# A change to a kernel

A Trainium2 kernel in Tile for eight cores. Each change is traced through the code before it is run; then its result is given, and at the end why.

## The inputs

From the reference program:

~~~python
kernel_name = 'mk_seq_postln_d1_jaxref_r4_a7640d'
_drawn_inputs = setup_float32
def setup_float32(seed: int=0):
    np.random.seed(seed)
    _w = jnp.asarray
    def _L0_attn_setup():
        import jax, jax.numpy as jnp
        import numpy as np
        B, S, D, H = (2, 512, 512, 16)
        HD = D // H
        key = jax.random.key(0)
        kx, kq, kk, kv, ko = jax.random.split(key, 5)
        scale = 1.0 / np.sqrt(D)
        return {'x': jax.random.normal(kx, (B, S, D), dtype=jnp.float32), 'wq': jax.random.normal(kq, (D, D), dtype=jnp.float32) * scale, 'wk': jax.random.normal(kk, (D, D), dtype=jnp.float32) * scale, 'wv': jax.random.normal(kv, (D, D), dtype=jnp.float32) * scale, 'wo': jax.random.normal(ko, (D, D), dtype=jnp.float32) * scale}
    _L0_attn_in = _L0_attn_setup()
    def _L0_ffn_setup():
        import jax, jax.numpy as jnp
        import numpy as np
        RANK = 64
        SCALING = 1.0 / RANK
        TEMPERATURE = 1.0
        key = jax.random.key(0)
        k_x, k_a, k_b, k_w = jax.random.split(key, 4)
        B_, S, D = (4, 512, 512)
        E, R, O = (8, RANK, 512)
        x = jax.random.normal(k_x, (B_, S, D), dtype=jnp.float32)
        A = jax.random.normal(k_a, (E, R, D), dtype=jnp.float32) * (1.0 / np.sqrt(D))
        Bw = jax.random.normal(k_b, (E, O, R), dtype=jnp.float32) * 0.02
        Wr = jax.random.normal(k_w, (E, D), dtype=jnp.float32) * (1.0 / np.sqrt(D))
        br = jnp.zeros((E,), dtype=jnp.float32)
        return {'x': x, 'A': A, 'B': Bw, 'Wr': Wr, 'br': br}
    _L0_ffn_in = _L0_ffn_setup()
    _d = {'L0_attn_x': _L0_attn_in['x'], 'L0_attn_wq': _L0_attn_in['wq'], 'L0_attn_wk': _L0_attn_in['wk'], 'L0_attn_wv': _L0_attn_in['wv'], 'L0_attn_wo': _L0_attn_in['wo'], 'L0_ffn_A': _L0_ffn_in['A'], 'L0_ffn_B': _L0_ffn_in['B'], 'L0_ffn_Wr': _L0_ffn_in['Wr'], 'L0_ffn_br': _L0_ffn_in['br']}
    _x0 = _d['L0_attn_x']
    _d['L0_attn_x'] = jax.random.normal(jax.random.fold_in(jax.random.key(0), 1), (4, 1024, 512), dtype=_x0.dtype)
    del _x0
    return _d
def setup_float32(seed=0):
    import zlib
    import numpy as np
    out = dict(_drawn_inputs(seed))
    spreads = {'L0_ffn_br': (0.0, 0.8)}
    factors = {'L0_ffn_A': 8.0, 'L0_ffn_B': 8.0, 'L0_ffn_Wr': 8.0}
    for name, (base, spread) in spreads.items():
        noise = np.random.default_rng([zlib.crc32(name.encode()), seed]).standard_normal(out[name].shape)
        drawn = base * np.exp(spread * noise) if base else spread * noise
        out[name] = jnp.asarray(drawn.astype(out[name].dtype))
    for name, factor in factors.items():
        out[name] = (out[name] * factor).astype(out[name].dtype)
    return out
def setup_inputs():
    return {k: jnp.asarray(v).astype(jnp.bfloat16) for k, v in setup_float32(0).items()}
~~~

## The kernel

This version passes the check below.

~~~python
import concourse.bass as bass
import concourse.tile as tile
from concourse import mybir
from concourse.masks import make_identity
from concourse.replica_groups import get_cc_xor_peer_info
BF = mybir.dt.bfloat16
F32 = mybir.dt.float32
U32 = mybir.dt.uint32
ACT = mybir.ActivationFunctionType
OP = mybir.AluOpType
GROUP = [list(range(8))]
NQT = 4
SHIFT = 56.0
Z_MIN, Z_MAX = 1e-25, 1e36
ARMS = 128
PBUFS = 28
PRIO_PV = (40, 40, 42, 30)
PRIO_POST = (41, 41.5, 43)
LAT = 0.19
def input_shard_spec():
    return {
        "L0_attn_wo": ("hbm", ("core_a", "core_b")),
        "L0_ffn_A": ("hbm", None, ("core_a", "core_b")),
        "L0_ffn_B": (("core_a", "core_b"), "hbm", None),
    }
def kernel(tc, ins, outs):
    from contextlib import ExitStack
    with ExitStack() as ctx:
        Kernel(tc, ins, outs, ctx).run()
class Op:
    def __init__(self, eng, dur, fn, deps, prio, pool, n, rel):
        self.eng, self.dur, self.fn, self.prio = eng, dur, fn, prio
        self.deps = [(d, LAT) if isinstance(d, Op) else d for d in deps if d is not None]
        self.pool, self.n, self.rel = pool, n, rel
        self.end = None
class Plan:
    def __init__(self):
        self.ops, self.seq = [], 0
    def op(self, eng, dur, fn, deps=(), prio=100, pool=None, n=1, rel=()):
        o = Op(eng, dur, fn, deps, prio, pool, n, rel)
        o.idx = len(self.ops)
        self.ops.append(o)
        return o
    def run(self, bufs, scores, exps, idle, start=0.0):
        free = {}
        allocs = {p: [] for p in bufs}
        todo = list(self.ops)
        is_score = {o: k for k, o in enumerate(scores)}
        nxt = 0
        while todo:
            best, ready = None, []
            while nxt < len(scores) and scores[nxt].end is not None:
                nxt += 1
            for o in todo:
                t = max(free.get(o.eng, start), start)
                ok = True
                for d, lat in o.deps:
                    if d.end is None:
                        ok = False
                        break
                    t = max(t, d.end + (lat if d.eng != o.eng else 0.0 if o.eng == "P" else 0.1))
                if not ok:
                    continue
                if o.pool:
                    al, nb = allocs[o.pool], bufs[o.pool]
                    for j in range(o.n):
                        i = len(al) + j - nb
                        if i >= 0:
                            r = al[i]
                            if r is None or r.end is None:
                                ok = False
                                break
                            t = max(t, r.end + LAT)
                    if not ok:
                        continue
                if o.eng == "P" and o not in is_score and 1 <= nxt < len(scores):
                    k = nxt
                    e0 = exps[k - 1][0]
                    if e0.end is not None:
                        due = e0.end
                    else:
                        pend = [e for q in exps[:k] for e in q if e.end is None]
                        due = free.get("A", start) + 0.91 * (pend.index(e0) + 1)
                        if scores[k - 1].end is not None:
                            due = max(due, scores[k - 1].end + 0.91)
                    if all(d.end is not None for d, _ in scores[k].deps if d is not e0 and d.eng != "A"):
                        if t + o.dur > due + 0.22 and t >= due - 0.9:
                            t = max(t, due + 0.01) + 0.35
                key = (t, o.prio, o.idx)
                if nxt >= len(scores):
                    ready.append((t, o))
                if best is None or key < best[0]:
                    best = (key, o)
            assert best is not None, "nothing can run"
            (t, _, _), o = best
            if nxt >= len(scores) and o.eng in "PV" and o.prio > 20:
                for t2, c in ready:
                    if c.eng == o.eng and c.prio <= 20 and t2 < t + o.dur - 0.05 and (best[0][2] == o.idx or t2 < t):
                        t, o = t2, c
                        break
            if o.eng == "P":
                gap = t - free.get("P", start)
                if nxt >= len(scores):
                    idle(int((gap - 0.1) / 0.33), True)
                elif nxt > 0 and gap > 0.3:
                    al, nb = allocs["m"], bufs["m"]
                    if all(r is not None and r.end is not None and r.end + LAT < t - gap for r in al[-nb:]):
                        idle(int((gap - 0.1) / 0.14), False)
            o.start, o.end = t, t + o.dur
            free[o.eng] = o.end
            if o.pool:
                al = allocs[o.pool]
                for j in range(o.n):
                    al.append(o.rel_ops[j])
            todo.remove(o)
            o.fn()
        return max(o.end for o in self.ops)
class Kernel:
    def __init__(self, tc, ins, outs, ctx):
        self.tc, self.nc, self.ins, self.out = tc, tc.nc, ins, outs[0]
        self.per = ctx.enter_context(tc.sbuf_pool(name="per", bufs=1))
        self.wk = ctx.enter_context(tc.sbuf_pool(name="wk", bufs=2))
        self.pp = ctx.enter_context(tc.sbuf_pool(name="pp", bufs=PBUFS))
        self.ps = ctx.enter_context(tc.psum_pool(name="ps", bufs=3))
        self.pm = ctx.enter_context(tc.psum_pool(name="pm", bufs=2))
        self.plan = Plan()
        self.t = {}
    def load(self):
        nc, per, ins = self.nc, self.per, self.ins
        x = ins["L0_attn_x"]
        w = {n: ins["L0_attn_" + n][:, :].rearrange("(t p) d -> p t d", p=128) for n in ("wq", "wk", "wv")}
        self.xs = per.tile([128, 4, 512], BF, name="xs")
        self.wraw = {n: per.tile([128, 2, 512], BF, name="raw" + n) for n in ("wq", "wk")}
        self.rraw = per.tile([128, 4, 128], BF, name="rraw")
        E = mybir.EngineType
        for arm in self.tc.SwitchCoreId([E.SP, E.Activation], n=ARMS):
            b, h = arm.logical % 8 // 2, arm.logical % 2
            xv = x[b, h * 512 : h * 512 + 512, :].rearrange("(t p) d -> p t d", p=128)
            j, ic = arm.logical % 2, arm.logical % 8 // 2
            cols = slice(ic * 128, ic * 128 + 128)
            nc.sync.dma_start(out=self.xs[:, 0, :], in_=xv[:, 0, :])
            nc.scalar.dma_start(out=self.xs[:, 1, :], in_=xv[:, 1, :])
            nc.sync.dma_start(out=self.wraw["wk"][:, 0, :], in_=w["wk"][:, 0, :])
            nc.scalar.dma_start(out=self.wraw["wq"][:, 0, :], in_=w["wq"][:, 0, :])
            nc.sync.dma_start(out=self.xs[:, 2:4, :], in_=xv[:, 2:4, :])
            for n in ("wk", "wq"):
                nc.sync.dma_start(out=self.wraw[n][:, 1, :], in_=w[n][:, 1, :])
            nc.sync.dma_start(out=self.rraw[:, 0:2, :], in_=w["wv"][:, 2 * j : 2 * j + 2, cols])
            for m, n in ((2, "wk"), (3, "wq")):
                nc.sync.dma_start(out=self.rraw[:, m, :], in_=w[n][:, 2 + j, cols])
        self.zero = per.tile([128, 512], BF, name="zero")
        nc.vector.memset(self.zero[:], 0.0)
        self.ident = per.tile([128, 128], BF, name="ident")
        make_identity(nc, self.ident[:])
        self.lraw = per.tile([128, 3, 2, 128], BF, name="lraw")
        nc.sync.dma_start(out=self.lraw[:, 0], in_=ins["L0_attn_wo"][:, :].rearrange("(t p) j -> p t j", p=128))
        nc.sync.dma_start(out=self.lraw[:, 1], in_=ins["L0_ffn_A"][:, :, :].rearrange("e r d -> (e r) d").rearrange("(t p) j -> p t j", p=128))
        for e in range(2):
            nc.sync.dma_start(out=self.lraw[:, 2, :, e * 64 : e * 64 + 64], in_=ins["L0_ffn_B"][e, :, :].rearrange("(t p) r -> p t r", p=128))
        self.wrs = per.tile([8, 512], BF, name="wrs")
        nc.sync.dma_start(out=self.wrs[:], in_=ins["L0_ffn_Wr"][:, :])
        self.brow = per.tile([1, 8], BF, name="brow")
        nc.sync.dma_start(out=self.brow[:], in_=ins["L0_ffn_br"][:].rearrange("(a e) -> a e", a=1))
        self.br = per.tile([128, 8], BF, name="br")
        nc.sync.dma_start(out=self.br[:], in_=ins["L0_ffn_br"][:].partition_broadcast(128))
        self.xT = [per.tile([128, 4, 256], BF, name=f"xT{i}") for i in range(2)]
        self.wT = {n: [per.tile([128, 4, 128], BF, name=f"{n}T{g}") for g in range(2)] for n in ("wq", "wk")}
        self.rmine = per.tile([128, 4, 128], BF, name="rmine")
        self.rall8 = per.tile([128, 8, 4, 128], BF, name="rall8")
        self.qT = [[per.tile([128, 256], BF, name=f"qT{g}{i}") for i in range(2)] for g in range(4)]
        self.kT = [[per.tile([128, 512], BF, name=f"kT{i}{g}") for g in range(4)] for i in range(2)]
        self.vA = [[per.tile([128, 2, 16, 33], BF, name=f"vA{i}{c}") for c in range(2)] for i in range(2)]
        for c in range(2):
            nc.gpsimd.memset(self.vA[0][c][:, :, :, 32:33], 1.0)
        self.lmine = per.tile([128, 3, 256], BF, name="lmine")
        self.lall = per.tile([128, 8, 3, 256], BF, name="lall")
        self.ones = per.tile([1, 128], BF, name="ones")
        nc.gpsimd.memset(self.ones[:], 1.0)
        self.WrT = per.tile([128, 4, 8], BF, name="WrT")
        self.iota = per.tile([128, 8], F32, name="iota")
        nc.gpsimd.iota(self.iota[:], pattern=[[1, 8]], base=0, channel_multiplier=0, allow_small_or_imprecise_dtypes=True)
        self.mhalf = per.tile([128, 1], F32, name="mhalf")
        nc.gpsimd.memset(self.mhalf[:], -0.5)
        self.rall = per.tile([128, NQT, 16, 1], F32, name="rall")
        self.flag = per.tile([128, 5], F32, name="flag")
        self.flags = per.tile([128, 8], F32, name="flags")
        nc.gpsimd.memset(self.flags[:], 0.0)
        self.flagb = per.tile([128, 2], BF, name="flagb")
        nc.gpsimd.memset(self.flagb[:], 1.0)
        self.flagi = per.tile([1, 1], mybir.dt.int32, name="flagi")
        self.ao = [per.tile([128, 16, 32], BF, name=f"ao{i}") for i in range(NQT)]
        self.ga = [per.tile([128, 8, 512], BF, name=f"ga{i}") for i in range(NQT)]
    def op(self, *a, **kw):
        return self.plan.op(*a, **kw)
    def psum(self, pool, shape, dt):
        if pool == "m":
            return self.pm.tile(shape, dt, name="m", tag="m")
        return self.ps.tile(shape, dt, name="s", tag="s", offset=0)
    def through_psum(self, pe, shape, dt, cost, evacs, deps, prio, pool="m", parts=1):
        box = []
        def fill(i):
            if i == 0:
                box.append(self.psum(pool, shape, dt))
            pe(*box, *([i] if parts > 1 else []))
        p = first = self.op("P", cost / parts, lambda: fill(0), deps, prio, pool)
        for i in range(1, parts):
            p = self.op("P", cost / parts, (lambda i=i: fill(i)), [p], prio - 0.5)
        outs = [self.op(e, c, (lambda f=f: f(box[0])), [p], prio) for e, c, f in evacs]
        first.rel_ops = [outs[-1]]
        return outs
    def copy(self, eng, out, in_):
        if eng == "A":
            self.nc.scalar.copy(out, in_)
        else:
            self.nc.vector.tensor_copy(out, in_)
    def transposes(self, blocks, evacs, deps, prio, pool="m"):
        n = len(blocks)
        def pe(t):
            for j, b in enumerate(blocks):
                self.nc.tensor.transpose(t[:, j, :], b(), self.ident[:])
        return self.through_psum(pe, [128, n, 128], BF, 0.068 * n, evacs, deps, prio, pool)
    def tx(self, tt, deps, prio, pool="m", eng="V"):
        blocks = [(lambda dc=dc: self.xs[:, tt, dc * 128 : dc * 128 + 128]) for dc in range(4)]
        f = lambda t: self.copy(eng, self.xT[tt // 2][:, :, tt % 2 * 128 : tt % 2 * 128 + 128], t[:])
        return self.transposes(blocks, [(eng, 0.33 if eng == "V" else 0.48, f)], deps, prio, pool)
    def tw(self, n, j, deps, prio, pool="m", eng="V"):
        blocks = [(lambda ic=ic: self.wraw[n][:, j, ic * 128 : ic * 128 + 128]) for ic in range(4)]
        f = lambda t: self.copy(eng, self.wT[n][j][:], t[:])
        return self.transposes(blocks, [(eng, 0.33 if eng == "V" else 0.48, f)], deps, prio, pool)
    def weight(self, n, g, ic):
        if g < 2:
            return self.wT[n][g][:, ic, :]
        return self.rall8[:, 2 * ic + g - 2, 2 if n == "wk" else 3, :]
    def wv(self, ic):
        return self.rall8[:, 2 * ic : 2 * ic + 2, 0:2, :]
    def share(self, mine, every, sem, deps):
        def send():
            cc = self.cc
            inc = cc.remote_dma_broadcast_einops(every, mine, remote_sem=cc.sems[sem], local_sem=cc.sems[14], repeat="R p f -> S p R f")
            cc.wait_inc(cc.sems[sem], inc, acquire=[every])
        return self.op("G", 0.1, send, deps, 1)
    def rest_t(self, deps, prio):
        blocks = [(lambda j=j: self.rraw[:, j, :]) for j in range(4)]
        done = self.transposes(blocks, [("V", 0.33, lambda t: self.copy("V", self.rmine[:], t[:]))], deps, prio)
        return (self.share(self.rmine[:].rearrange("p m f -> p (m f)"), self.rall8[:].rearrange("p r m f -> p r (m f)"), 12, done), 5.0)
    def proj(self, n, g, i, deps, prio, pool="m", eng="V"):
        dst = self.qT[g][i][:] if n == "wq" else self.kT[0][g][:, 256 * i : 256 * i + 256]
        def pe(t, part):
            for ic in (2 * part, 2 * part + 1):
                self.nc.tensor.matmul(t[:], lhsT=self.weight(n, g, ic), rhs=self.xT[i][:, ic, :], start=(ic == 0), stop=(ic == 3))
        f = lambda t: self.copy(eng, dst, t[:])
        return self.through_psum(pe, [128, 256], F32, 0.52, [(eng, 0.33, f)], deps, prio, pool, 2)
    def vproj(self, c, deps, prio):
        def pe(t, part):
            for ic in (part,):
                self.nc.tensor.matmul(
                    t[:],
                    lhsT=self.xT[c // 2][:, ic, c % 2 * 128 : c % 2 * 128 + 128],
                    rhs=self.wv(ic),
                    start=(ic == 0),
                    stop=(ic == 3),
                )
        f = lambda t: self.copy("V", self.vA[0][c // 2][:, c % 2, :, 0:32], t[:].rearrange("p (h d) -> p h d", d=32))
        return self.through_psum(pe, [128, 512], F32, 1.06, [("V", 0.6, f)], deps, prio, parts=4)
    def exchange(self, src, dst, sem, deps):
        def send():
            for arm in self.tc.SwitchCoreId([mybir.EngineType.Pool], n=ARMS):
                to = get_cc_xor_peer_info(arm.logical, 1, node_id_4=arm.node_id_4)
                self.cc.remote_dma(
                    dst, src, remote_sem=self.cc.sems[sem], local_sem=self.cc.sems[13], pid=to.peer_pid, routing_id=to.peer_routing_id, dma_engine_mask=to.peer_dma_mask
                )
        def wait():
            for arm in self.tc.SwitchCoreId([mybir.EngineType.Pool], n=ARMS):
                to = get_cc_xor_peer_info(arm.logical, 1, node_id_4=arm.node_id_4)
                self.cc.wait_inc(self.cc.sems[sem], bin(to.peer_dma_mask).count("1"), acquire=[dst])
        return (self.op("G", 0.1, lambda: (send(), wait()), deps, 1), 2.6)
    def late_t(self, deps, prio):
        blocks = [(lambda m=m, t=t: self.lraw[:, m, t, :]) for m in range(3) for t in range(2)]
        def f(t):
            tv = t[:].rearrange("p (m t) o -> p m (t o)", m=3)
            self.copy("V", self.lmine[:, 0:2, :], tv[:, 0:2, :])
            self.nc.vector.tensor_scalar(out=self.lmine[:, 2, :], in0=tv[:, 2, :], scalar1=1.0 / 64.0, scalar2=None, op0=OP.mult)
        done = self.transposes(blocks, [("V", 0.6, f)], deps, prio)[-1]
        return [(self.share(self.lmine[:].rearrange("p m f -> p (m f)"), self.lall[:].rearrange("p r m f -> p r (m f)"), 4, [done]), 7.5)]
    def late(self, m, j):
        return self.lall[:, 2 * j : 2 * j + 2, m, :]
    def wr_t(self, deps, prio):
        def pe(t):
            for dc in range(4):
                self.nc.tensor.transpose(t[:, dc, :], self.wrs[:, dc * 128 : dc * 128 + 128], self.ident[0:8, 0:8])
        return self.through_psum(pe, [128, 4, 8], BF, 0.15, [("V", 0.1, lambda t: self.copy("V", self.WrT[:], t[:]))], deps, prio)
    def warm(self, n):
        t = self.psum("s", [128, 512], F32)
        for _ in range(n):
            self.nc.tensor.matmul(t[:], lhsT=self.zero[:, 0:128], rhs=self.zero[:], start=True, stop=True)
    def scores(self, q):
        qts, g, src, cs = q
        nq = 128 * len(qts)
        s = self.s[q] = [self.psum("s", [128, 2, len(cs), nq], F32) for _ in range(2)]
        q0 = 128 * (qts[0] % 2)
        for ci, c in enumerate(cs):
            for h in range(4):
                self.nc.tensor.matmul(
                    s[h // 2][:, h % 2, ci, :],
                    lhsT=self.kT[src][g][32 * h : 32 * h + 32, c * 128 : c * 128 + 128],
                    rhs=self.qT[g][qts[0] // 2][32 * h : 32 * h + 32, q0 : q0 + nq],
                    start=True,
                    stop=True,
                )
    def exp(self, q, u):
        qts, g, src, cs = q
        p = self.pp.tile([128, 2, len(cs), 128 * len(qts)], BF, name="p", tag="p")
        self.nc.scalar.activation(p[:], self.s[q][u][:], ACT.Exp, bias=-SHIFT)
        for ci, c in enumerate(cs):
            for j, qt in enumerate(qts):
                for h in range(2):
                    self.P[qt, g, src, c, 2 * u + h] = p[:, h, ci, j * 128 : j * 128 + 128]
    def pv_pe(self, t, qt, g, srcs, heads=range(4)):
        for h in heads:
            for src in srcs:
                for c in range(4):
                    self.nc.tensor.matmul(
                        t[:, h, :],
                        lhsT=self.P[qt, g, src, c, h],
                        rhs=self.vA[src][c // 2][:, c % 2, g * 4 + h, :],
                        start=(src == 0 and c == 0 and h == 0),
                        stop=(src == 1 and c == 3 and h == 3),
                        skip_group_check=True,
                    )
    def pv_norm(self, t, qt, g, h0=0, h1=4):
        nc = self.nc
        z = self.w([128, 4, 1], F32, "z")
        a, b = g * 4 + h0, g * 4 + h1
        r = self.rall[:, qt, a:b, :]
        nc.vector.tensor_scalar(out=z[:, h0:h1], in0=t[:, h0:h1, 32:33], scalar1=1e-30, scalar2=None, op0=OP.max)
        nc.vector.reciprocal(r, z[:, h0:h1])
        nc.vector.tensor_tensor(out=self.ao[qt][:, a:b, :], in0=t[:, h0:h1, 0:32], in1=r.to_broadcast([128, h1 - h0, 32]), op=OP.mult)
    def pv(self, qt, g, deps, prio):
        return self.through_psum(
            lambda t, part: self.pv_pe(t, qt, g, (0, 1), (part,)),
            [128, 4, 33],
            F32,
            0.85,
            [("V", 0.5, lambda t: self.pv_norm(t, qt, g))],
            deps,
            prio,
            parts=4,
        )[0]
    def pv_last(self, qt, g, own, sib, prio):
        box = []
        def first(h):
            if h == 0:
                box.append(self.psum("m", [128, 4, 33], F32))
            self.pv_pe(box[0], qt, g, (0,), [h])
        p0 = pa = self.op("P", 0.12, lambda: first(0), own, 39, "m")
        for h in range(1, 4):
            p0 = self.op("P", 0.12, (lambda h=h: first(h)), [p0], 39)
        p1 = self.op("P", 0.22, lambda: self.pv_pe(box[0], qt, g, (1,), (0, 1)), [p0, sib[0]], prio)
        p2 = self.op("P", 0.22, lambda: self.pv_pe(box[0], qt, g, (1,), (2, 3)), [p1, sib[1]], prio)
        b = self.op("V", 0.45, lambda: self.pv_norm(box[0], qt, g), [p2], prio)
        pa.rel_ops = [b]
        return b
    def all_sent(self):
        cc = self.cc
        cc.wait_inc(
            cc.sems[14],
            2 * self.nc.gpsimd.remote_dma_broadcast_local_sem_inc,
            acquire_for_writing=[self.lmine[:], self.rmine[:]],
            block_collective=True,
        )
        src = [t[:] for t in self.kT[0] + self.vA[0]]
        for arm in self.tc.SwitchCoreId([mybir.EngineType.Pool], n=ARMS):
            to = get_cc_xor_peer_info(arm.logical, 1, node_id_4=arm.node_id_4)
            cc.wait_inc(cc.sems[13], len(src) * bin(to.peer_dma_mask).count("1"), acquire_for_writing=src, block_collective=True)
    def unsafe(self):
        nc, f = self.nc, self.flag
        r = self.rall[:].rearrange("p a b c -> p (a b c)")
        nc.vector.tensor_reduce(out=f[:, 0:1], in_=r, axis=mybir.AxisListType.X, op=OP.max)
        nc.vector.tensor_reduce(out=f[:, 1:2], in_=r, axis=mybir.AxisListType.X, op=OP.min)
        nc.vector.tensor_scalar(out=f[:, 2:3], in0=f[:, 0:1], scalar1=1.0 / Z_MIN, scalar2=None, op0=OP.is_gt)
        nc.vector.tensor_scalar(out=f[:, 3:4], in0=f[:, 1:2], scalar1=1.0 / Z_MAX, scalar2=f[:, 2:3], op0=OP.is_lt, op1=OP.add)
    def send_flags(self):
        cc, sem, nc = self.cc, self.cc.sems[5], self.nc
        for arm in self.tc.SwitchCoreId([mybir.EngineType.Pool], n=ARMS):
            r = arm.logical % 8
            if r:
                to = get_cc_xor_peer_info(arm.logical, r, node_id_4=arm.node_id_4)
                cc.remote_dma(
                    self.flags[:, r : r + 1], self.flag[:, 3:4], remote_sem=sem, pid=to.peer_pid, routing_id=to.peer_routing_id, dma_engine_mask=to.peer_dma_mask
                )
            else:
                nc.gpsimd.tensor_copy(self.flags[:, 0:1], self.flag[:, 3:4])
                cc.wait_inc(sem, self.from_all(arm), acquire=[self.flags[:]])
    def from_all(self, arm):
        masks = [get_cc_xor_peer_info(arm.logical ^ q, q, node_id_4=arm.node_id_4).peer_dma_mask for q in range(1, 8)]
        return sum(bin(m).count("1") for m in masks)
    def any_flag(self):
        nc = self.nc
        nc.vector.tensor_reduce(out=self.flag[:, 4:5], in_=self.flags[:], axis=mybir.AxisListType.X, op=OP.max)
        nc.vector.tensor_copy(self.flagb[:, 0:1], self.flag[:, 4:5])
        t = self.bank(1)
        nc.tensor.matmul(t[0:1, 0:1], lhsT=self.flagb[:, 0:1], rhs=self.flagb[:, 1:2], start=True, stop=True)
        nc.vector.tensor_copy(self.flagi[:], t[0:1, 0:1])
    def gather(self, qb, o):
        ga, cc, sem, nc = self.ga[qb], self.cc, self.cc.sems[qb], self.nc
        ov = self.out[:, :, :].rearrange("a (h t p) d -> t p a h d", p=128, h=2)
        E = mybir.EngineType
        engines = [E.Pool, E.SP] + ([E.Activation] if qb == NQT - 1 else [])
        for arm in self.tc.SwitchCoreId(engines, n=ARMS):
            r = arm.logical % 8
            if r:
                to = get_cc_xor_peer_info(arm.logical, r, node_id_4=arm.node_id_4)
                cc.remote_dma(
                    ga[:, r, :], o[:], remote_sem=sem, pid=to.peer_pid, routing_id=to.peer_routing_id, dma_engine_mask=to.peer_dma_mask
                )
            else:
                nc.sync.dma_start(out=ov[qb, :, 0, 0], in_=o[:])
                inc = self.from_all(arm)
                cc.wait_inc(sem, inc, acquire=[ga[:]])
                q2 = nc.scalar if qb == NQT - 1 else nc.sync
                q2.dma_start(out=ov[qb, :, 0, 1], in_=ga[:, 1, :])
                nc.sync.dma_start(out=ov[qb, :, 1], in_=ga[:, 2:4, :])
                q2.dma_start(out=ov[qb, :, 2], in_=ga[:, 4:6, :])
                nc.sync.dma_start(out=ov[qb, :, 3], in_=ga[:, 6:8, :])
    def w(self, shape, dt, name):
        return self.wk.tile(shape, dt, name=name, tag=name)
    def norm(self, d, y, o, deps, prio, eng="G"):
        nc = self.nc
        st = lambda: d[y + "st"]
        def stats():
            d[y + "st"] = self.w([128, 6], F32, "st")
            d[y + "mv"] = self.w([128, 2], F32, "mv")
            d[y + "rs"] = self.w([128, 2], F32, "rs")
            nc.vector.bn_stats(d[y + "st"][:], d[y][:])
            nc.vector.bn_aggr(d[y + "mv"][:], d[y + "st"][:])
        def rstd():
            rs = d[y + "rs"]
            nc.gpsimd.tensor_scalar(out=rs[:, 0:1], in0=d[y + "mv"][:, 1:2], scalar1=1e-5, scalar2=None, op0=OP.add)
            nc.gpsimd.tensor_tensor(out=rs[:, 1:2], in0=rs[:, 0:1], in1=self.mhalf[:], op=OP.pow)
        def fin():
            d[o] = self.w([128, 512], BF, o)
            (nc.gpsimd if eng == "G" else nc.vector).tensor_scalar(
                out=d[o][:], in0=d[y][:], scalar1=d[y + "mv"][:, 0:1], scalar2=d[y + "rs"][:, 1:2], op0=OP.subtract, op1=OP.mult
            )
        a = self.op("V", 0.85, stats, deps, prio)
        b = self.op("G", 0.8, rstd, [a], prio)
        return self.op(eng, 2.1 if eng == "G" else 0.46, fin, [b], prio)
    def mm4(self, t, lhs, m, start=True, js=range(4), stop=True):
        for j in js:
            rhs = self.WrT[:, j, :] if m is None else self.late(m, j)
            self.nc.tensor.matmul(t[:, :], lhsT=lhs[:, j, :], rhs=rhs, start=(start and j == js[0]), stop=(stop and j == 3))
    def flip(self, d, src, dst, deps, prio):
        def f(t):
            d[dst] = self.w([128, 4, 128], BF, dst)
            self.copy("V", d[dst][:], t[:])
        blocks = [(lambda j=j: d[src][:, j * 128 : j * 128 + 128]) for j in range(4)]
        return self.transposes(blocks, [("V", 0.34, f)], deps, prio)[-1]
    def turn(self, d, qt, js, deps, prio, eng="V"):
        def f(t):
            if js[0] == 0:
                d["aT"] = self.w([128, 4, 128], BF, "aT")
            self.copy(eng, d["aT"][:, js[0] : js[-1] + 1, :], t[:])
        blocks = [(lambda j=j: self.ao[qt][:, 4 * j : 4 * j + 4, :].rearrange("p h d -> p (h d)")) for j in js]
        return self.transposes(blocks, [(eng, 0.08 + 0.065 * len(js), f)], deps, prio)[-1]
    def router_steps(self, d, with_bias):
        nc = self.nc
        def rt1():
            if with_bias:
                d["l"] = self.w([128, 8], F32, "l")[:]
            for n, dt, c in (("mx", F32, 8), ("ix", U32, 8), ("ixf", F32, 1), ("nm", F32, 1), ("e", F32, 8), ("se", F32, 2)):
                d[n] = self.w([128, c], dt, n)
            d["oh"] = self.w([128, 8, 1], F32, "oh")
            if with_bias:
                nc.vector.tensor_tensor(out=d["l"], in0=d["lp"][:], in1=self.br[:], op=OP.add)
            else:
                d["l"] = d["lp0"][:, 0:8]
        def rt2():
            nc.vector.max(d["mx"][:], d["l"])
            nc.vector.tensor_scalar(out=d["nm"][:], in0=d["mx"][:, 0:1], scalar1=-1.0, scalar2=None, op0=OP.mult)
        def rt3():
            nc.vector.max_index(d["ix"][:], d["mx"][:], d["l"])
            nc.vector.tensor_copy(d["ixf"][:], d["ix"][:, 0:1])
        def rte():
            nc.scalar.activation(d["e"][:], d["l"], ACT.Exp, bias=d["nm"][:], accum_out=d["se"][:, 0:1])
        def rt4():
            nc.vector.reciprocal(d["se"][:, 1:2], d["se"][:, 0:1])
            nc.vector.tensor_scalar(
                out=d["oh"][:, :, 0], in0=self.iota[:], scalar1=d["ixf"][:], scalar2=d["se"][:, 1:2], op0=OP.is_equal, op1=OP.mult
            )
        return rt1, rt2, rte, rt3, rt4
    def router(self, d, lg, prio, with_bias):
        rt1, rt2, rte, rt3, rt4 = self.router_steps(d, with_bias)
        l = self.op("V", 0.1 if with_bias else 0.01, rt1, [lg], prio)
        m = self.op("V", 0.3, rt2, [l], prio)
        e = self.op("A", 0.3, rte, [m], -20)
        i = self.op("V", 0.2, rt3, [m], prio)
        oh = self.op("V", 0.3, rt4, [e, i], prio)
        return (l if with_bias else i), e, oh
    def mask(self, d, t, e0, e1):
        if e0 == 0:
            d["hm"] = self.w([128, 512], BF, "hm")
        self.nc.vector.tensor_tensor(
            out=d["hm"][:, e0 * 64 : e1 * 64].rearrange("p (e r) -> p e r", r=64),
            in0=t[:, e0 * 64 : e1 * 64].rearrange("p (e r) -> p e r", r=64),
            in1=d["oh"][:, e0:e1, :].to_broadcast([128, e1 - e0, 64]),
            op=OP.mult,
        )
    def post_body(self, qb, pvs, late, wr, prio):
        nc = self.nc
        d = {}
        at = self.turn(d, qb, range(4), pvs, prio)
        def add1(t):
            d["y"] = self.w([128, 512], F32, "y")
            nc.vector.tensor_tensor(out=d["y"][:], in0=t[:], in1=self.xs[:, qb, :], op=OP.add)
        mm = lambda lhs, m: lambda t, part: self.mm4(t[:], d[lhs], m, start=not part, js=(part,), stop=True)
        y = self.through_psum(mm("aT", 0), [128, 512], F32, 1.06, [("V", 0.61, add1)], [at] + late, prio, parts=4)[-1]
        x1 = self.norm(d, "y", "x1", [y], prio, "V")
        x1t = self.flip(d, "x1", "x1T", [x1], prio)
        def lfill():
            d["lp"] = self.psum("m", [128, 8], F32)
            self.mm4(d["lp"][:], d["x1T"], None)
        lg = self.op("P", 0.12, lfill, [x1t] + wr, prio, "m")
        l, _, oh = self.router(d, lg, prio, True)
        lg.rel_ops = [l]
        hm = self.through_psum(mm("x1T", 1), [128, 512], F32, 1.06, [("V", 0.61, lambda t: self.mask(d, t, 0, 8))], [(l, 0.0), x1t] + late, prio, parts=4)[-1]
        hm.deps.append((oh, LAT))
        ht = self.flip(d, "hm", "hT", [hm], prio)
        def add2(t):
            d["y2"] = self.w([128, 512], F32, "y2")
            nc.vector.tensor_tensor(out=d["y2"][:], in0=t[:], in1=d["x1"][:], op=OP.add)
        y2 = self.through_psum(mm("hT", 2), [128, 512], F32, 1.06, [("V", 0.61, add2)], [ht] + late, prio, parts=4)[-1]
        o = self.norm(d, "y2", "o", [y2], prio)
        self.op("G", 0.1, lambda: self.gather(qb, d["o"]), [o], 1)
    def idle(self, n, tail):
        if n <= 0:
            return
        if not tail:
            t = self.psum("m", [128, 256], F32)
        else:
            if not self.idle_tile:
                self.idle_tile.append(self.bank(2))
            t = self.idle_tile[0]
        cols = 512 if tail else 256
        for _ in range(n):
            self.nc.tensor.matmul(t[:], lhsT=self.zero[:, 0:128], rhs=self.zero[:, 0:cols], start=True, stop=True)
    def bank(self, n):
        return self.ps.tile([128, 512], F32, name=f"bank{n}", offset=2048 * n, bufs=1)
    def stage(self, d, key, cost, fn, deps, prio, n):
        def f():
            d[key] = self.bank(n)
            fn(d[key])
        return self.op("P", cost, f, deps, prio)
    def ln_tail(self, d, y, o, dep, prio, cuts):
        nc = self.nc
        def stats():
            d[y + "st"] = self.w([128, 6], F32, "st")
            d[y + "mv"] = self.w([128, 2], F32, "mv")
            d[y + "rs"] = self.w([128, 2], F32, "rs")
            d[o] = self.w([128, 512], BF, o)
            nc.vector.bn_stats(d[y + "st"][:], d[y][:, 0:512])
            nc.vector.bn_aggr(d[y + "mv"][:], d[y + "st"][:])
        def rstd():
            rs = d[y + "rs"]
            nc.gpsimd.tensor_scalar(out=rs[:, 0:1], in0=d[y + "mv"][:, 1:2], scalar1=1e-5, scalar2=None, op0=OP.add)
            nc.gpsimd.tensor_tensor(out=rs[:, 1:2], in0=rs[:, 0:1], in1=self.mhalf[:], op=OP.pow)
        def fin(a, b):
            nc.vector.tensor_scalar(
                out=d[o][:, a:b], in0=d[y][:, a:b], scalar1=d[y + "mv"][:, 0:1], scalar2=d[y + "rs"][:, 1:2], op0=OP.subtract, op1=OP.mult
            )
        a = d["stats"] = self.op("V", 0.85, stats, [dep], prio)
        b = self.op("G", 0.8, rstd, [a], prio)
        r = []
        for c0, c1 in zip(cuts, cuts[1:]):
            r.append(self.op("V", 0.12 + 0.00104 * (c1 - c0), (lambda c0=c0, c1=c1: fin(c0, c1)), [b] + r[-1:], prio))
        return r
    def flip_tail(self, d, src, dst, halves, prio):
        r = []
        for k, dep in enumerate(halves):
            def f(t, k=k):
                if k == 0:
                    d[dst] = self.w([128, 4, 128], BF, dst)
                self.copy("AV"[k], d[dst][:, 2 * k : 2 * k + 2, :], t[:])
            blocks = [(lambda j=j: d[src][:, j * 128 : j * 128 + 128]) for j in (2 * k, 2 * k + 1)]
            r.append(self.transposes(blocks, [("AV"[k], 0.28 if k == 0 else 0.2, f)], [dep] + r[-1:], prio)[-1])
        return r
    def post_tail(self, qb, pvs, free, late, wr, prio, unsafe):
        nc = self.nc
        d = {}
        def y0(t):
            nc.tensor.matmul(t[:, 0:512], lhsT=self.ident[:], rhs=self.xs[:, qb, :], start=True, stop=False)
        at0 = self.turn(d, qb, range(3), pvs[:3], 30)
        ya = self.stage(d, "y", 0.22, y0, [free, at0], 30, 3)
        yb = self.op("P", 0.65, lambda: self.mm4(d["y"], d["aT"], 0, start=False, js=range(3), stop=False), [ya, at0] + late, 30)
        at1 = self.turn(d, qb, [3], pvs[3:] + [at0], prio, "A")
        yb = self.op("P", 0.22, lambda: self.mm4(d["y"], d["aT"], 0, start=False, js=[3]), [yb, at1], prio)
        x1 = self.ln_tail(d, "y", "x1", yb, prio, (0, 256, 512))
        unsafe.deps.append((d["stats"], 0.0))
        def lfill0(t):
            nc.tensor.matmul(t[:, 0:8], lhsT=self.ones[:], rhs=self.brow[:], start=True, stop=False)
        x1t = self.flip_tail(d, "x1", "x1T", x1, prio)
        lg0 = self.stage(d, "lp0", 0.2, lfill0, [yb], prio, 4)
        lg = self.op("P", 0.12, lambda: self.mm4(d["lp0"][:, 0:8], d["x1T"], None, start=False), [lg0] + x1t + wr, prio)
        i, e, oh = self.router(d, lg, prio, False)
        hp = self.stage(d, "hp", 0.87, lambda t: self.mm4(t[:], d["x1T"], 1), [lg] + late, prio, 5)
        hm = [self.op("V", 0.35, lambda: self.mask(d, d["hp"], 0, 4), [hp, oh], prio)]
        hm.append(self.op("V", 0.35, lambda: self.mask(d, d["hp"], 4, 8), hm[:], prio))
        def y20(t):
            nc.tensor.matmul(t[:, 0:512], lhsT=self.ident[:], rhs=d["x1"][:], start=True, stop=False)
        y2a = self.stage(d, "y2", 0.22, y20, [hp], prio, 0)
        ht = self.flip_tail(d, "hm", "hT", hm, prio)
        y2b = self.op("P", 0.87, lambda: self.mm4(d["y2"], d["hT"], 2, start=False), [y2a] + ht, prio)
        o = self.ln_tail(d, "y2", "o", y2b, prio, (0, 512))
        self.op("G", 0.1, lambda: self.gather(qb, d["o"]), o, 1)
        self.op("V", 0.6, self.any_flag, [o[-1], (self.sent_flags, 5.0)], 200)
    def run(self):
        tc = self.tc
        self.idle_tile = []
        self.P, self.s = {}, {}
        self.load()
        E = mybir.EngineType
        first, second = (0, 1), (2, 3)
        quads = []
        for g, src in ((0, 0), (1, 0), (0, 1), (1, 1), (2, 0), (2, 1), (3, 0), (3, 1)):
            quads += [(first, g, src, (0, 1)), (first, g, src, (2, 3))]
        for qt in second:
            quads += [((qt,), g, src, (0, 1, 2, 3)) for g in range(4) for src in range(2)]
        def arrive(t):
            return self.op("D%.2f" % t, t, lambda: None, prio=0)
        X = [arrive(t) for t in (2.6, 3.0, 4.7)]
        WR, WO = (arrive(t) for t in (6.8, 8.6))
        WK, WQ = [arrive(3.5), arrive(5.2)], [arrive(3.9), arrive(5.7)]
        xT = [self.tx(0, [X[0]], 0, "s", "V") + self.tx(1, [X[1]], 0, "s", "A"), None]
        K, Q, KS = {}, {}, {}
        tk, tq = {}, {}
        tk[0] = self.tw("wk", 0, [WK[0]], 1, "m", "V")
        tq[0] = self.tw("wq", 0, [WQ[0]], 2, "m", "A")
        K[0, 0] = self.proj("wk", 0, 0, xT[0] + tk[0], 3, "s", "V")
        Q[0, 0] = self.proj("wq", 0, 0, xT[0] + tq[0], 3, "s", "A")
        xT[1] = self.tx(2, [X[2]], 5) + self.tx(3, [X[2]], 5)
        K[0, 1] = self.proj("wk", 0, 1, xT[1] + tk[0], 6)
        rest = self.rest_t([WR], 8)
        for g in range(1, 4):
            pr = (10, 6, 12, 20)[g]
            tk[g] = self.tw("wk", g, [WK[g]], pr) if g < 2 else [rest]
            for i in range(2):
                K[g, i] = self.proj("wk", g, i, xT[i] + tk[g], pr + 1)
            tq[g] = self.tw("wq", g, [WQ[g]], pr + 2) if g < 2 else [rest]
            Q[g, 0] = self.proj("wq", g, 0, xT[0] + tq[g], pr + 3)
        for g in range(4):
            KS[g] = self.exchange(self.kT[0][g][:], self.kT[1][g][:], 6 + g, K[g, 0] + K[g, 1])
        VS = []
        for c in range(2):
            v = self.vproj(2 * c, xT[c] + [rest], 16) + self.vproj(2 * c + 1, xT[c] + [rest], 16)
            VS += v + [self.exchange(self.vA[0][c][:].rearrange("p c h d -> p (c h d)"), self.vA[1][c][:].rearrange("p c h d -> p (c h d)"), 10 + c, v)]
        for g in range(4):
            Q[g, 1] = self.proj("wq", g, 1, xT[1] + tq[g], 60 + g)
        late = self.late_t([WO], 25)
        wr = self.wr_t([WO], 50)
        self.op("G", 0.1, self.all_sent, [(a, 8.0) for a, _ in VS[2::3] + list(KS.values())] + [(late[0][0], 12.0)], 1)
        S, X2, of = [], [], {}
        for q in quads:
            qts, g, src, cs = q
            kd = [KS[g]] if src else sum((K[g, c] for c in sorted({c // 2 for c in cs})), [])
            s = self.op("P", 0.46, (lambda q=q: self.scores(q)), kd + Q[g, qts[0] // 2], -10, "s", 2)
            es = [self.op("A", 0.91, (lambda q=q, u=u: self.exp(q, u)), [s], 0) for u in range(2)]
            s.rel_ops = es
            S.append(s)
            X2.append(es)
            for qt in qts:
                of.setdefault((qt, g), []).append(es)
        done = {}
        pvs = {}
        for qt in range(NQT):
            for g in range(4):
                es = of[qt, g]
                if (qt, g) == (3, 3):
                    pvs[qt, g] = self.pv_last(qt, g, es[0], es[1], 5)
                else:
                    pvs[qt, g] = self.pv(qt, g, es[-1] + es[-2] + VS, PRIO_PV[qt])
                for e in es:
                    done[e[0]] = done[e[1]] = pvs[qt, g]
        flat = [e for es in X2 for e in es]
        for k in range(PBUFS, len(flat)):
            flat[k].deps.append((done[flat[k - PBUFS]], LAT))
        for qt in range(NQT):
            mine = [pvs[qt, g] for g in range(4)]
            if qt < NQT - 1:
                self.post_body(qt, mine, late, wr, PRIO_POST[qt])
            else:
                unsafe = self.op("V", 0.6, self.unsafe, mine, 21)
                self.sent_flags = self.op("G", 0.1, self.send_flags, [unsafe], 50)
                self.post_tail(qt, mine, flat[61], late, wr, 20, unsafe)
        shared = self.ga + self.kT[1] + self.vA[1] + [self.lall, self.rall8, self.flags]
        with tc.collective(replica_groups=GROUP, shared_outs=[t[:] for t in shared], sems=15) as self.cc:
            with tc.manual_schedule(engines={E.PE, E.Activation, E.Pool, E.DVE, E.SP}):
                self.warm(5)
                end = self.plan.run({"m": 2, "s": 3}, S, X2, self.idle)
            unsafe = self.nc.values_load(self.flagi[0:1, 0:1], min_val=0, max_val=1 << 20, skip_runtime_bounds_check_because="a count of flags")
            with tc.If(unsafe > 0):
                self.slow()
    def slow(self):
        nc, tc, ins = self.nc, self.tc, self.ins
        kT = self.ga[0][:].rearrange("p (g t) f -> p g (t f)", g=4)
        qT = self.ga[1][:].rearrange("p (g t) f -> p g (t f)", g=4)
        self.vF, self.xF = self.ga[2], self.ga[3]
        xT = self.wk.tile([128, 4, 1024], BF, name="xF")
        with tc.For_i(0, 4, 1) as b:
            nc.gpsimd.dma_start(
                out=self.xF[:], in_=ins["L0_attn_x"][bass.ds(b, 1), :, :].rearrange("a (t p) d -> p (a t) d", p=128)
            )
            for t in range(8):
                self.slow_flip(xT[:, :, t * 128 : t * 128 + 128], self.xF[:, t, :])
            for dst, n in ((kT, "wk"), (qT, "wq")):
                for g in range(4):
                    for th in range(2):
                        m = self.psum("m", [128, 512], F32)
                        for ic in range(4):
                            nc.tensor.matmul(
                                m[:], lhsT=self.weight(n, g, ic), rhs=xT[:, ic, th * 512 : th * 512 + 512], start=(ic == 0), stop=(ic == 3)
                            )
                        nc.vector.tensor_copy(dst[:, g, th * 512 : th * 512 + 512], m[:])
            for c in range(8):
                m = self.psum("m", [128, 512], F32)
                for ic in range(4):
                    nc.tensor.matmul(
                        m[:], lhsT=xT[:, ic, c * 128 : c * 128 + 128], rhs=self.wv(ic), start=(ic == 0), stop=(ic == 3)
                    )
                nc.vector.tensor_copy(self.vF[:, c, :], m[:])
            with tc.For_i(0, 8, 1) as t:
                self.slow_tile(b, t, kT, qT)
    def slow_flip(self, out, src):
        m = self.psum("m", [128, 4, 128], BF)
        for j in range(4):
            self.nc.tensor.transpose(m[:, j, :], src[:, j * 128 : j * 128 + 128], self.ident[:])
        self.nc.vector.tensor_copy(out, m[:])
    def slow_tile(self, b, t, kT, qT):
        nc, w = self.nc, self.w
        qt = w([128, 4, 128], BF, "aT")
        nc.vector.tensor_copy(qt[:], qT[:, :, bass.ds(t * 128, 128)])
        xo = w([128, 512], BF, "hm")
        nc.vector.tensor_copy(xo[:], self.xF[:, bass.ds(t, 1), :].rearrange("p a d -> p (a d)"))
        at = w([128, 16, 32], BF, "o")
        for h in range(16):
            r0, g = 32 * (h % 4), h // 4
            sc = self.psum("s", [128, 1024], F32)
            for th in range(2):
                nc.tensor.matmul(
                    sc[:, th * 512 : th * 512 + 512],
                    lhsT=qt[r0 : r0 + 32, g, :],
                    rhs=kT[r0 : r0 + 32, g, th * 512 : th * 512 + 512],
                    start=True,
                    stop=True,
                )
            st = w([128, 4], F32, "sst")
            nc.vector.tensor_reduce(out=st[:, 0:1], in_=sc[:], axis=mybir.AxisListType.X, op=OP.max)
            nc.vector.tensor_scalar(out=st[:, 1:2], in0=st[:, 0:1], scalar1=-1.0, scalar2=None, op0=OP.mult)
            p = self.pp.tile([128, 1024], BF, name="p", tag="p")
            nc.scalar.activation(p[:], sc[:], ACT.Exp, bias=st[:, 1:2], accum_out=st[:, 2:3])
            nc.vector.reciprocal(st[:, 3:4], st[:, 2:3])
            pt = self.pp.tile([128, 8, 128], BF, name="p", tag="p")
            m = self.psum("m", [128, 8, 128], BF)
            for c in range(8):
                nc.tensor.transpose(m[:, c, :], p[:, c * 128 : c * 128 + 128], self.ident[:])
            nc.vector.tensor_copy(pt[:], m[:])
            m = self.psum("m", [128, 32], F32)
            for c in range(8):
                nc.tensor.matmul(m[:], lhsT=pt[:, c, :], rhs=self.vF[:, c, h * 32 : h * 32 + 32], start=(c == 0), stop=(c == 7))
            nc.vector.tensor_scalar(out=at[:, h, :], in0=m[:], scalar1=st[:, 3:4], scalar2=None, op0=OP.mult)
        aT = w([128, 4, 128], BF, "x1T")
        self.slow_flip(aT[:], at[:].rearrange("p h d -> p (h d)"))
        x1 = w([128, 512], BF, "x1")
        self.slow_norm(x1, lambda m: self.mm4(m, aT, 0), xo)
        x1T = w([128, 4, 128], BF, "hT")
        self.slow_flip(x1T[:], x1[:])
        d = {}
        d["lp"] = self.psum("m", [128, 8], F32)
        self.mm4(d["lp"], x1T, None)
        for f in self.router_steps(d, True):
            f()
        hp = self.psum("m", [128, 512], F32)
        self.mm4(hp, x1T, 1)
        self.mask(d, hp, 0, 8)
        hT = w([128, 4, 128], BF, "hT")
        self.slow_flip(hT[:], d["hm"][:])
        o = w([128, 512], BF, "o")
        self.slow_norm(o, lambda m: self.mm4(m, hT, 2), x1)
        nc.gpsimd.dma_start(out=self.out[bass.ds(b, 1), bass.ds(t * 128, 128), :].rearrange("a p d -> (a p) d"), in_=o[:])
    def slow_norm(self, out, mm, res):
        nc = self.nc
        m = self.psum("m", [128, 512], F32)
        mm(m)
        y = self.w([128, 512], F32, "y")
        nc.vector.tensor_tensor(out=y[:], in0=m[:], in1=res[:], op=OP.add)
        st, mv, rs = self.w([128, 6], F32, "st"), self.w([128, 2], F32, "mv"), self.w([128, 2], F32, "rs")
        nc.vector.bn_stats(st[:], y[:])
        nc.vector.bn_aggr(mv[:], st[:])
        nc.gpsimd.tensor_scalar(out=rs[:, 0:1], in0=mv[:, 1:2], scalar1=1e-5, scalar2=None, op0=OP.add)
        nc.gpsimd.tensor_tensor(out=rs[:, 1:2], in0=rs[:, 0:1], in1=self.mhalf[:], op=OP.pow)
        nc.vector.tensor_scalar(out=out[:], in0=y[:], scalar1=mv[:, 0:1], scalar2=rs[:, 1:2], op0=OP.subtract, op1=OP.mult)
~~~

## The check

Each version is built for the chip and then run in the instruction-level simulator with its race detector on. The run must end, and the outputs must be finite and agree with the reference within bounds. A version can fail by a data race, a semaphore race, a deadlock, NaN or inf, wrong values, a read of memory that it has not written, or a refusal by the build. The simulator fills memory that was never written with NaN and refuses most reads of bytes that still belong to an earlier tile. Tile gives a tile its slot at its first write; tiles of one tag take their slots in the order in which the code first writes them, while other ready work may be reordered; a deadlock over slots is found when the kernel is built. The race detector takes semaphore waits and drains, with what follows from them, as order. Queue order serves between TensorE's matmuls and transposes, except in the row-tile case below; on another engine it does not order a compute instruction's write after an earlier compute instruction's read, whatever the distance. It also counts as data races, when nothing orders them, two engines on one PSUM bank and 32-partition quadrant, reads included; two matmuls from different row tiles of one tiling mode into one bank and quadrant; and two Pool instructions in which different Q7 cores both read or both write the same 16 partitions, the cores being counted from each operand's start partition. A wait on an engine's compute instruction covers its earlier compute instructions. Most reads of SBUF or PSUM bytes last written under another tensor's name are refused, padding included.

## Change 1, to the kernel above

~~~diff
--- before.py
+++ after.py
@@ -14,8 +14,8 @@
 Z_MIN, Z_MAX = 1e-25, 1e36
 ARMS = 128
 PBUFS = 28
-PRIO_PV = (40, 40, 42, 30)
-PRIO_POST = (41, 41.5, 43)
+PRIO_PV = (27, 27.5, 28, 30)
+PRIO_POST = (41, 41.5, 36)
 LAT = 0.19
 def input_shard_spec():
     return {
~~~

### Trace

1. Hunk 1, the only one. `PRIO_PV` goes from (40, 40, 42, 30) to (27, 27.5, 28, 30), and `PRIO_POST` from (41, 41.5, 43) to (41, 41.5, 36). These feed `prio` of the `pv` ops and of the three `post_body` calls. No tile, shape, semaphore or index changes. What can move is the emission order, hence the order of allocations in tag "m" and in the wk tags (bufs=2).

2. How far does a priority reach? `key = (t, o.prio, o.idx)`, so it decides only between ops with the same start time, and `ok` still needs every dependency's `end`. All consumers are therefore emitted after their producers. Each cross-engine edge that carries data is real tile dataflow, which Tile tracks. New order alone creates no unsynchronised access.

3. Who is overtaken? `rest_t` 8, K and Q[g,0] projections at most 23, vproj 16 and late 25 all remain ahead of 27. wr at 50 and Q[g,1] at 60 were already behind 40. Changed pairs are PV of qt 2 (28) against bodies 0 and 1, and body 2 (36) against bodies 0 and 1 and against `pv_last`'s first part (39).

4. Can the planner stall on "nothing can run"? Tag "m" has two slots; an allocation asks that the one two back has `r.end`. `pv` parts run at prio minus 0.5: the 27.0 parts of qt 1 tie with a new qt 0 `pv` at 27, and idx favours qt 0. That opens two groups, each needing only its own parts and one DVE evacuation. Both finish, so a third simply waits.

5. Does `pv_last` hold a slot in a cycle? It waits for sib, the exps of quad 31, flat[62] and flat[63]. Those depend on `done[flat[34]]`, which is pvs[2, 0]. Its own exps flat[60], flat[61] depend on `done[flat[32]]`, also pvs[2, 0], so that `pv` was finished before `pv_last` opened. Body 2 at 36 may take slots ahead of it, but each of its "m" users ends in an evacuation that does not need `pv_last`. No cycle.

6. The p tiles: first reuse is flat[28] after `done[flat[0]]` = pvs[1, 0], because the later qt overwrites. A middle one is flat[32], waiting on flat[4], group 2's or 1's `pv` as quads dictate. The last is flat[63] on flat[35] = pvs[2, 0]. Earlier PVs only free these sooner.

7. The wk tags are not modelled by the planner. Could body 2 write its x1 while body 0 still needs its own? Slots: x1 of body 0, body 1, then body 2 in whichever slot is released first. Body 0's x1 is released by `add2`. If body 2's `fin` were emitted on DVE before both body 0's `add2` and body 1's, DVE would wait on itself: a deadlock.

8. Estimate with T0 the end of quad 15's exps. PV(0,3) and PV(1,3) take 1.7 of PE, so body 0 begins near T0+2. Its chain through turn, mm 1.06, add .61, stats .85, rstd .8, fin .46, flip, router, hp, mask, flip, mm and add2, with gaps, is about 14: `add2` near T0+16. Body 2 needs the qt 2 exps, 16 × 0.91 = 14.6, then PV(2,3): near T0+16; its x1 comes about 6 later, T0+22. The margin is several microseconds.

9. Is body 1 starved instead until the tail wants its slot? The tail's x1 needs the `add2` of two of the three bodies emitted first. The tail's exps end near T0+29 and its x1 near T0+33. Body 2 needs about 4.1 of PE over a chain of more than 10, so body 1 gets the holes and also had T0+3 to T0+16. It should end well before. x1T, hm, hT and the router tags live shorter still, so the same ordering covers them.

10. Tag "s" and the `bank` offsets: score order and the early "s" users are unaffected by these tuples, and `free` stays flat[61]. Mid-run `idle` takes an "m" tile only when the last two are released. Gathers use `cc.sems[qb]`, one each, with the same program on all cores, so a swapped gather order meets no other wait.

11. Weighing: the riskiest access is body 2's `d["x1"]` write into body 0's slot; what closes it is body 2's dependency on pvs[2, g] through `[at] + late`, which places it after body 0's `add2` by estimate, not by proof. A slot deadlock is the residual fault. The forecast is a pass.

Verdict before the run: it passes the check (chance of passing: 79 in 100).

### Result

The version deadlocked.

~~~text
concourse.bass_interp.DeadlockException: Deadlock detected!
Tile x1_4515 (needed by I-4516, InstTensorScalarPtr from kernel.py::442) is waiting for a slot of tag 'x1' (without tag= or offset=, a tile's tag is its name) of pool 'wk' (bufs=2); all of that tag's slots are held by x1_4113, x1_4226.
If the tiles on a line above must be live at the same time, raise bufs= for their tag or give some of them another tag.
Core 0, ins I-4521, InstTensorTensor from kernel.py::530 deadlocked waiting for instruction I-4516, InstTensorScalarPtr from kernel.py::442 to start in instruction I-4521
Core 0, ins I-4545, InstBNStats from kernel.py::434 deadlocked waiting for instruction I-4521, InstTensorTensor from kernel.py::530 to complete in instruction I-4545
Core 0, ins I-4546, InstBNStatsAggregate from kernel.py::435 deadlocked waiting for instruction I-4545, InstBNStats from kernel.py::434 to complete in instruction I-4546
Core 0, ins I-4548, InstMatmult from kernel.py::220 deadlocked waiting for instruction I-4516, InstTensorScalarPtr from kernel.py::442 to complete in instruction I-4548
Core 0, ins I-4549, InstMatmult from kernel.py::220 deadlocked waiting for instruction I-4516, InstTensorScalarPtr from kernel.py::442 to complete in instruction I-4549
Core 0, ins I-4549, InstMatmult from kernel.py::220 deadlocked waiting for instruction I-4548, InstMatmult from kernel.py::220 to start in instruction I-4549
Core 0, ins I-4550, InstMatmult from kernel.py::220 deadlocked waiting for instruction I-4548, InstMatmult from kernel.py::220 to start in instruction I-4550
Core 0, ins I-4551, InstMatmult from kernel.py::220 deadlocked
~~~

## Trying a fix

Step 7 found it: `x1_4515` is body 2's, `x1_4113` and `x1_4226` bodies 0 and 1's; I-4516 is `fin`, I-4521 likely an `add2`. The 36 set it off. A repair can plan the slot-freeing `add2` before a successor's `turn`, the tail's included.

~~~diff
--- before.py
+++ after.py
@@ -509,5 +509,5 @@
         nc = self.nc
         d = {}
-        at = self.turn(d, qb, range(4), pvs, prio)
+        at = self.turn(d, qb, range(4), pvs + self.adds[max(qb - 2, 0) : max(qb - 1, 0)], prio)
         def add1(t):
             d["y"] = self.w([128, 512], F32, "y")
@@ -530,4 +530,5 @@
             nc.vector.tensor_tensor(out=d["y2"][:], in0=t[:], in1=d["x1"][:], op=OP.add)
         y2 = self.through_psum(mm("hT", 2), [128, 512], F32, 1.06, [("V", 0.61, add2)], [ht] + late, prio, parts=4)[-1]
+        self.adds.append(y2)
         o = self.norm(d, "y2", "o", [y2], prio)
         self.op("G", 0.1, lambda: self.gather(qb, d["o"]), [o], 1)
@@ -589,5 +590,5 @@
         def y0(t):
             nc.tensor.matmul(t[:, 0:512], lhsT=self.ident[:], rhs=self.xs[:, qb, :], start=True, stop=False)
-        at0 = self.turn(d, qb, range(3), pvs[:3], 30)
+        at0 = self.turn(d, qb, range(3), pvs[:3] + self.adds[qb - 2 : qb - 1], 30)
         ya = self.stage(d, "y", 0.22, y0, [free, at0], 30, 3)
         yb = self.op("P", 0.65, lambda: self.mm4(d["y"], d["aT"], 0, start=False, js=range(3), stop=False), [ya, at0] + late, 30)
@@ -617,4 +618,5 @@
         self.idle_tile = []
         self.P, self.s = {}, {}
+        self.adds = []
         self.load()
         E = mybir.EngineType
~~~

Body 2 cannot start before body 0's `add2` is planned, nor the tail before body 1's, so at most two x1 tiles await DVE work. No body depends on its successor, so the new edges form no cycle. What remains includes st, mv and rs, shared by both norms of a body and still unmodelled, and body 2 possibly overtaking body 1, which reorders gathers alike on every core. Those risks are smaller than the closed one. Chance of passing: 77 in 100.

The patched version passed the check.

The patched version passed, so these edges remove the deadlock with 36 kept; it was not run on a chip. The message names no body: calling `x1_4515` body 2's is an inference. That I-4521 is an `add2` is firmer: the patch's second hunk starts at line 530, the `tensor_tensor` in `add2`. The run isolated neither 36 nor the tail's edge, so "The 36 set it off" is not shown. x1 needs the edge only at `fin`, so a repair need not place it before a successor's `turn`; placed there, it also gives up overlap of the body's first ops. `st`, `mv` and `rs` stay unmodelled and could take edges too.

## Why change 1 failed

The rule comes from the message and the code: on one engine, a write that needs a third slot of a two-slot tag must be emitted behind the read that frees one. `self.plan.run({"m": 2, "s": 3}, ...)` counts only the PSUM tags, and `manual_schedule` keeps what it emits. Before the change only ordering protected x1: body 2 at 43 ranked behind both other bodies.

On a chip. The build stops while the instructions are being ordered, so no program exists and nothing reaches a chip.

The trace in hindsight. Step 7 wrote down the very cycle, and step 8 dismissed it: "The margin is several microseconds." That estimate gave body 0 a chain that starts near T0+2 and runs almost uncontended. The code puts its PE ops, at 41, behind qt 2 PVs at 28 and body 2 at 36 where start times tie, shares two "m" slots among them, and delays a PE op that collides with due scores (`t = max(t, due + 0.01) + 0.35`).

Step 9 rested on the same estimate. Step 11 is false where it says body 2's dependency on `pvs[2, g]` closes the risk: `[at] + late` contains no `add2` and no x1 release. The patched version adds that missing edge through `self.adds`. `Plan.run` shows before any run that no wk tag is counted, so nothing in the failing version keeps a third x1 from being emitted before the first two are released. Step 2's account of producers and consumers leaves that release edge out; step 7 supplied it.

Step 2 is also too narrow in saying that a priority decides only between equal start times: once all scores are emitted, `c.prio <= 20` lets an op pass one that starts earlier, though no changed priority crosses 20. Step 3's list of changed pairs is incomplete: the PVs of qt 0 to 2, formerly at 40 and 42, now also pass the qt 3 PVs and the tail's first ops at 30 and the first part of `pv_last` at 39, and the first parts of qt 0 no longer tie with those of qt 1.

To carry over. When priorities change in a planner that fixes engine order, check each rotating tag the planner does not model: with two slots, and the write and the read on one engine, the third write must be planned behind the last read of one of the two tiles that hold them. A dependency, or counting the tag in the planner, guarantees that; a time estimate does not.
